# A change to a kernel

A Trainium2 kernel in Tile for eight cores. Each change is traced through the code before it is run; then its result is given, and at the end why.

## The inputs

From the reference program:

~~~python
kernel_name = 'mk_adj_preln_d2_adj_r2_e70964'
_drawn_inputs = setup_float32
def setup_float32(seed: int=0):
    np.random.seed(seed)
    _w = jnp.asarray
    def _rec_inputs():
        import jax
        import jax.numpy as jnp
        _gk = jax.random.key(0)
        x = -0.0005207 + 1.001 * jax.random.normal(jax.random.fold_in(_gk, 1), (4096, 128), jnp.float32)
        _a = jax.random.bernoulli(jax.random.fold_in(_gk, 2), 0.00195312, (4096, 4096))
        _a = jnp.logical_or(_a, jnp.swapaxes(_a, -1, -2))
        _a = jnp.logical_or(_a, jnp.eye(4096, dtype=bool))
        _af = _a.astype(jnp.float32)
        _af = _af * jax.random.uniform(jax.random.fold_in(_gk, 3), (4096, 4096), jnp.float32, 0.05, 2.05)
        adj = _af
        return (x, adj)
    x, adj = _rec_inputs()
    def _L0_gnn_setup():
        import jax, jax.numpy as jnp
        import numpy as np
        N = 4096
        D = 128
        CUTOFF = 1.0
        MU = 1.0
        SIGMA = 0.5
        def sensitivity(r, mu, sigma):
            return jnp.exp(-(1.0 / r - 1.0 / mu) ** 2 / (2.0 * sigma * sigma))
        key = jax.random.key(0)
        k_z, k_d, k_w = jax.random.split(key, 3)
        z = jax.random.normal(k_z, (N, D), dtype=jnp.float32)
        dist_matrix = jax.random.uniform(k_d, (N, N), dtype=jnp.float32) * 2.0 + 0.05
        W = jax.random.normal(k_w, (D, D), dtype=jnp.float32)
        B = jnp.zeros((D,), dtype=jnp.float32)
        return {'z': z, 'dist_matrix': dist_matrix, 'W': W, 'B': B}
    _L0_gnn_all = _L0_gnn_setup()
    _L0_gnn_in = {k: v for k, v in _L0_gnn_all.items() if k in ('W', 'B')}
    del _L0_gnn_all
    def _L1_gnn_setup():
        import jax, jax.numpy as jnp
        import numpy as np
        N = 4096
        D_IN = 128
        D_OUT = 128
        key = jax.random.key(0)
        k1, k2, k3 = jax.random.split(key, 3)
        x = jax.random.normal(k1, (N, D_IN), dtype=jnp.float32)
        adj = jax.random.uniform(k2, (N, N), dtype=jnp.float32)
        W = jax.random.normal(k3, (D_OUT, D_IN), dtype=jnp.float32) * (1.0 / np.sqrt(D_IN))
        return {'x': x, 'adj': adj, 'W': W}
    _L1_gnn_all = _L1_gnn_setup()
    _L1_gnn_in = {k: v for k, v in _L1_gnn_all.items() if k in ('W',)}
    del _L1_gnn_all
    return {'x': x, 'adj': adj, 'L0_gnn_W': _L0_gnn_in['W'], 'L0_gnn_B': _L0_gnn_in['B'], 'L1_gnn_W': _L1_gnn_in['W']}
def setup_float32(seed=0):
    import zlib
    import numpy as np
    out = dict(_drawn_inputs(seed))
    spreads = {'L0_gnn_B': (0.0, 0.435)}
    factors = {}
    for name, (base, spread) in spreads.items():
        noise = np.random.default_rng([zlib.crc32(name.encode()), seed]).standard_normal(out[name].shape)
        drawn = base * np.exp(spread * noise) if base else spread * noise
        out[name] = jnp.asarray(drawn.astype(out[name].dtype))
    for name, factor in factors.items():
        out[name] = (out[name] * factor).astype(out[name].dtype)
    return out
def setup_inputs():
    return {k: jnp.asarray(v).astype(jnp.bfloat16) for k, v in setup_float32(0).items()}
~~~

## The kernel

This version passes the check below.

~~~python
import math
from contextlib import ExitStack
import concourse.bass as bass
from concourse import mybir
from concourse.libnrt import get_dma_mask_from_physical, logical_to_physical_core_id
BF = mybir.dt.bfloat16
F16 = mybir.dt.float16
F32 = mybir.dt.float32
I16 = mybir.dt.int16
U16 = mybir.dt.uint16
AF = mybir.ActivationFunctionType
OP = mybir.AluOpType
ET = mybir.EngineType
ALL = [list(range(8))]
CH = 4
NCH = 8
W = CH * 512
EPS = 1e-5
GSCALE = math.sqrt(math.pi) / 2.0
ONE = 0x3F80
LOW = 0x3E00
PIECES = ((0, 1), (2, 3))
EARLY = (1, 1, 1)
PAIRS = (0, 1)
ORDER = """
    heat:T heat:T d0:V heat:T heat:T a0:V heat:T stats:V heat:T p0:G heat:T d1:V deg1:T rs:A a1:V
    heat:T ln0:A hn:V heat:T p1:G deg2:T ex0:A d2:V a2:V deg0:T hT:A ia01:G p2:V ln1:A hm:T d3:V
    deg3:T ia00:V ex1:A a3:V heat:T q2:G sq0:A d4:V deg4:T ia11_0:G ia10_0:V a4:V heat:T heat:T p3:V
    ln2:A p4:G eg0:A d5:V deg5:T a5:V heat:T q3:V heat:T p5:G q4:V ex2:A d6:V deg6:T msg:A a6:V
    ln3:A heat:T ln4:A heat:T p6:V q5:G ex3:A deg7:T d7:V ex4:A q6:V ip3_0:G ln5:A a7:V heat:T ln6:A
    heat:T p7:V rdy:G ex5:A heat:T heat:T ex6:A q7:V heat:T ip2_0:V ln7:A ip6_1:G ia31_0:V arrive:D
    heat:T dsb:V ex7:A heat:T ia30_0:V ip6_0:G dct:T ia20_0:V ia11_1:V ia21_0:V g1_0:A ia61_0:G
    ia60_0:V ip5_1:V ip4_0:V ip7_0:V g23_0:A ip4_1:G m1_0:T ia40_0:V ia71_0:V m0:T ia70_0:V ia41_0:G
    ip5_0:V ia10_1:V g67_0:A ip2_1:V m23_0:T ia50_0:G ia51_0:V ip3_1:V ia41_1:V heat:T ia61_1:V
    ia21_1:G dcc:V g45_0:A ip7_1:V m67_0:T ia20_1:V diag:G ia60_1:V ia31_1:V heat:T ia51_1:V
    ia30_1:V ia71_1:G g1_1:A m45_0:T ia50_1:V xT:V g23_1:A dinv:G heat:T xa:V ia70_1:V xm:T heat:T
    ia40_1:G xb:V heat:T g67_1:A vm:T m1_1:T xt:V xp:G m23_1:T xz:V g45_1:A m67_1:T o:T m45_1:T
"""
def input_shard_spec():
    rows = ("core_a", "core_b", "hbm")
    return {"x": (rows, None), "adj": (rows, None)}
def kernel(tc, ins, outs):
    nc = tc.nc
    x, adj, w0, b0, w1 = (ins[k] for k in ("x", "adj", "L0_gnn_W", "L0_gnn_B", "L1_gnn_W"))
    out = outs[0]
    V, S, G, T = nc.vector, nc.scalar, nc.gpsimd, nc.tensor
    with (
        tc.sbuf_pool(name="sb", bufs=1) as sb,
        tc.sbuf_pool(name="wk", bufs=2) as wk,
        tc.psum_pool(name="pa", bufs=1) as pa,
        tc.psum_pool(name="pm", bufs=2) as pm,
        tc.psum_pool(name="pl", bufs=1) as pl,
        tc.manual_schedule(engines={ET.Activation, ET.DVE, ET.PE, ET.Pool, ET.SP}),
        ExitStack() as stack,
    ):
        msg_all = sb.tile([128, 8, 4, 128], BF, name="msg_all")
        z_all = [sb.tile([128, 8, 128], BF, name=f"z_all{b}") for b in range(4)]
        o_all = [sb.tile([128, 8, len(g), 128], BF, name=f"o_all{q}") for q, g in enumerate(PIECES)]
        shared = [msg_all[:]] + [z[:] for z in z_all] + [o[:] for o in o_all]
        xn = sb.tile([128, 4, 128], BF, name="xn")
        at_all = sb.tile([128, NCH * W + 512], BF, name="at_all")
        at = [at_all[:, c * W:(c + 1) * W].rearrange("p (k i) -> p k i", k=CH) for c in range(NCH)]
        w0s = sb.tile([128, 128], BF, name="w0s")
        w1s = sb.tile([128, 128], BF, name="w1s")
        b0s = sb.tile([1, 128], BF, name="b0s")
        S.dma_start(out=xn[:], in_=x[:, :].rearrange("(b p) d -> p b d", p=128))
        S.preload_act_table_set("natural_log_exp_and_others")
        flips = []
        for c in range(NCH):
            flips.append(nc.sync.dma_start_transpose(out=at[c], in_=adj[:, c * 512:(c + 1) * 512]))
            if c == 4:
                nc.sync.dma_start(out=w0s[:], in_=w0[:, :])
                nc.sync.dma_start(out=b0s[:], in_=b0[:].rearrange("(o d) -> o d", o=1))
        nc.sync.dma_start(out=w1s[:], in_=w1[:, :])
        pid = G.partition_id()
        ident = sb.tile([128, 128], BF, name="ident")
        G.memset(ident[:], 1.0)
        G.affine_select(out=ident[:], in_=ident[:], compare_op=OP.is_equal, fill=0.0, base=0, pattern=[[-1, 128]], channel_multiplier=1)
        ident32 = sb.tile([128, 128], F32, name="ident32")
        G.tensor_copy(ident32[:], ident[:])
        cmat = sb.tile([128, 128], BF, name="cmat")
        V.memset(cmat[:], 0.0)
        ones = sb.tile([128, 128], BF, name="ones")
        V.memset(ones[:], 1.0)
        mean_bf = sb.tile([128, 1], BF, name="mean_bf")
        V.memset(mean_bf[:], 1.0 / 128)
        mean_f = sb.tile([128, 1], F32, name="mean_f")
        V.memset(mean_f[:], 1.0 / 128)
        bias = sb.tile([128, 4], F32, name="bias")
        V.memset(bias[:, 0:1], -math.sqrt(2.0))
        V.memset(bias[:, 1:2], -1.0)
        V.memset(bias[:, 2:3], -math.log(GSCALE))
        V.memset(bias[:, 3:4], -2.0 - math.log(GSCALE))
        half = sb.tile([128, 4], F32, name="half")
        V.memset(half[:], -0.5)
        st = sb.tile([128, 4, 6], F32, name="st")
        mv = sb.tile([128, 4, 2], F32, name="mv")
        rs = sb.tile([128, 4], F32, name="rs")
        hn = sb.tile([128, 4, 128], BF, name="hn")
        hT = sb.tile([128, 4, 128], BF, name="hT")
        msg = sb.tile([128, 4, 128], BF, name="msg")
        xT = sb.tile([128, 512], BF, name="xT")
        w1T = sb.tile([128, 128], BF, name="w1T")
        dsb = sb.tile([128, 512], F32, name="dsb")
        dc = sb.tile([128, 8], F32, name="dc")
        dinv = sb.tile([128, 4], F32, name="dinv")
        deg_ps = pa.tile([128, 512], F32, name="deg_ps", tag="deg")
        agg_ps = [pa.tile([128, 256], F32, name=f"agg_ps{h}", tag=f"agg{h}") for h in range(2)]
        p1s, p2s, lns, vs, ips = ({} for _ in range(5))
        aa = sb.tile([128, NCH, CH, 512], BF, name="aa")
        hps, mps, dcp = [], [], []
        link = {}
        heat = pl.tile([128, 512], F32, name="heat", tag="l2")
        def warm(n):
            for _ in range(n):
                T.matmul(heat[:], lhsT=ident[:], rhs=ident[:, None, :].broadcast_to([128, 4, 128]), start=True, stop=True)
        def evac(E, out, in_, relu=False):
            if E is S:
                S.activation(out=out, in_=in_, func=AF.Relu) if relu else S.copy(out, in_)
            elif relu:
                V.tensor_scalar(out=out, in0=in_, scalar1=0.0, scalar2=None, op0=OP.max)
            else:
                V.tensor_copy(out, in_)
        def exchange(dst, src, k, how):
            cc, sems = link["cc"], link["sems"]
            cc.remote_dma_broadcast_einops(dst[:], src, remote_sem=sems[k], repeat=how)
            cc.wait_inc(sems[k], 16, acquire=[dst[:]])
        warm(8)
        xps = []
        def t_stats(E):
            xps.append(pl.tile([128, 4, 128], BF, name="xps", tag="l0"))
            for b in range(4):
                T.transpose(xps[0][:, b, :], xn[:, b, :], ident[:])
            warm(2)
            for b in range(4):
                V.bn_stats(out=st[:, b, :], in_=xn[:, b, :])
            for b in range(4):
                V.bn_aggr(out=mv[:, b, :], in_=st[:, b, :])
            V.tensor_scalar(out=rs[:], in0=mv[:, :, 1], scalar1=EPS, scalar2=None, op0=OP.add)
        def t_rs(E):
            S.activation(out=rs[:], in_=rs[:], func=AF.Ln)
            S.activation(out=rs[:], in_=rs[:], func=AF.Exp, scale=-0.5)
        def t_hn(E):
            for b in range(4):
                V.tensor_scalar(out=hn[:, b, :], in0=xn[:, b, :], scalar1=mv[:, b, 0:1], scalar2=rs[:, b:b + 1], op0=OP.subtract, op1=OP.mult)
            V.tensor_scalar(out=cmat[:], in0=ident[:], scalar1=-1.0 / 128, scalar2=None, op0=OP.add)
            hps.append(pm.tile([128, 4, 128], BF, name="hps", tag="m"))
            for b in range(4):
                T.transpose(hps[0][:, b, :], hn[:, b, :], ident[:])
        def t_hT(E):
            evac(E, hT[:], hps[0][:], relu=True)
        def t_msg(E):
            evac(E, msg[:], mps[0][:])
        def t_xT(E):
            evac(E, xT[:], xps[0][:].rearrange("p b d -> p (b d)"))
        def t_rdy(E):
            cc = link["cc"] = stack.enter_context(tc.collective(replica_groups=ALL, shared_outs=shared, sems=9))
            link["sems"] = cc.sems
            for sig in cc.barrier_signals:
                for f in flips:
                    tc.add_manual_dep(sig, f.ins.name, mybir.DependencyInfo(mybir.DependencyClass.Sync, mybir.DependencyReason.DATA), reason="transposes first")
            exchange(msg_all, msg[:], 0, "R p b d -> S p R b d")
        def own(b):
            return slice(256 * (b // 2) + b % 2, 256 * (b // 2) + 256, 2)
        wpp = []
        def t_dsb(E):
            V.tensor_scalar(out=dsb[:], in0=deg_ps[:], scalar1=1.0, scalar2=None, op0=OP.add)
        def t_dct(E):
            wpp.append(pl.tile([128, 128], BF, name="wps", tag="l1"))
            T.transpose(wpp[0][:], w1s[:], ident[:])
            dcp.append(pm.tile([128, 8], F32, name="dc_ps", tag="m"))
            dc_ps = dcp[0]
            for b in range(4):
                T.matmul(dc_ps[:, b:b + 1], lhsT=dsb[:, b * 128:(b + 1) * 128], rhs=mean_f[:], start=True, stop=True)
            for b in range(4):
                T.matmul(dc_ps[:, 4 + b:5 + b], lhsT=dsb[:, own(b)], rhs=mean_f[:], start=True, stop=True)
        def t_dcc(E):
            V.tensor_copy(w1T[:], wpp[0][:])
            V.tensor_copy(dc[:], dcp[0][:])
        def t_hm(E):
            mps.append(pm.tile([128, 4, 128], F32, name="mps", tag="m"))
            for b in range(4):
                T.matmul(mps[0][:, b, :], lhsT=hT[:, b, :], rhs=w0s[:], start=True, stop=False)
                T.matmul(mps[0][:, b, :], lhsT=ones[0:1, :], rhs=b0s[:], start=False, stop=True)
        def t_d(E, c):
            d = aa[:, c]
            if E is S:
                S.activation(out=d.bitcast(I16), in_=at[c].bitcast(I16), func=AF.Copy, bias=-float(ONE))
            else:
                V.tensor_scalar(out=d.bitcast(I16), in0=at[c].bitcast(I16), scalar1=-ONE, scalar2=None, op0=OP.add)
        tally = []
        def t_deg(E, c):
            for k in range(CH):
                tally.append(k)
                T.matmul(deg_ps[:], lhsT=ones[:], rhs=at[c][:, k, :], start=len(tally) == 1, stop=len(tally) == CH * NCH)
        def t_a(E, c):
            a = aa[:, c]
            V.tensor_scalar(out=a.bitcast(U16), in0=a.bitcast(U16), scalar1=0x10000 + LOW - ONE, scalar2=ONE - 0x10000, op0=OP.max, op1=OP.add)
        def t_p(E, c):
            p1 = p1s[c] = wk.tile([128, 2, 512], F16, name="p1", bufs=8)
            E.tensor_tensor(out=p1[:], in0=aa[:, c, 0:2, :], in1=aa[:, c, 2:4, :], op=OP.mult)
        def t_q(E, c):
            p2 = p2s[c] = wk.tile([128, 512], F16, name="p2", bufs=8)
            E.tensor_tensor(out=p2[:], in0=p1s[c][:, 0, :], in1=p1s[c][:, 1, :], op=OP.mult)
        def t_ln(E, c):
            if c in PAIRS:
                ln = lns[c] = wk.tile([128, 2, 512], F32, name="lnp", bufs=1)
                S.activation(out=ln[:], in_=p1s[c][:], func=AF.Ln)
            else:
                ln = lns[c] = wk.tile([128, 512], F32, name="ln", bufs=2)
                S.activation(out=ln[:], in_=p2s[c][:], func=AF.Ln)
        def t_ex(E, c):
            if c in PAIRS:
                v = ips[c] = wk.tile([128, 2, 512], F16, name="ip", bufs=8)
            else:
                v = vs[c] = wk.tile([128, 512], F16, name="v", bufs=8)
            S.activation(out=v[:], in_=lns[c][:], func=AF.Exp, scale=-1.0)
        def cols(h):
            return slice(0, 512) if h is None else slice(256 * h, 256 * h + 256)
        def size(h):
            return 512 if h is None else 256
        def t_ip(E, c, h=None):
            if c not in ips:
                ips[c] = wk.tile([128, 2, 512], F16, name="ip", bufs=8)
            i = cols(h)
            E.tensor_tensor(out=ips[c][:, :, i], in0=vs[c][:, None, i].broadcast_to([128, 2, size(h)]), in1=p1s[c][:, :, i], op=OP.mult)
        def t_ia(E, c, t, h=None):
            i = cols(h)
            a = aa[:, c, (t if c in PAIRS else 1 - t)::2, i]
            E.tensor_tensor(out=a.bitcast(F16), in0=ips[c][:, t, None, i].broadcast_to([128, 2, size(h)]), in1=a, op=OP.mult)
        def t_g(E, cs, h=None):
            g = aa[:, cs[0]:cs[-1] + 1:max(1, cs[-1] - cs[0]), :, cols(h)]
            S.activation(out=g, in_=g.bitcast(F16), func=AF.Derivative_Erf, scale=math.sqrt(2.0), bias=bias[:, 0:1])
        def t_sq(E, c):
            u = aa[:, c].bitcast(F16)
            if E is S:
                S.activation(out=u, in_=u, func=AF.Square, bias=bias[:, 1:2])
            else:
                V.tensor_scalar(out=u, in0=u, scalar1=-1.0, scalar2=None, op0=OP.add)
                V.tensor_tensor(out=u, in0=u, in1=u, op=OP.mult)
        def t_eg(E, c):
            S.activation(out=aa[:, c], in_=aa[:, c].bitcast(F16), func=AF.Exp, scale=-2.0, bias=bias[:, 2:3])
        count = [0, 0]
        def gather(cs, h):
            for e in (0, 1) if h is None else (h,):
                for c in cs:
                    for k in range(CH):
                        count[e] += 1
                        T.matmul(agg_ps[e][:], lhsT=msg_all[:, c, (k + 2) % CH, :], rhs=aa[:, c, k, cols(e)], start=count[e] == 1, stop=count[e] == CH * NCH)
        x1b = sb.tile([128, 512], BF, name="x1b")
        xcb = sb.tile([128, 256], BF, name="xcb")
        sq1 = sb.tile([128, 512], BF, name="sq1")
        h1 = sb.tile([128, 512], BF, name="h1")
        tt = [sb.tile([128, 2], F32, name=f"t{q}") for q in range(2)]
        ss = [sb.tile([128, 2], F32, name=f"s{q}") for q in range(2)]
        z = [sb.tile([128, 128], BF, name=f"z{b}") for b in range(4)]
        xc = {}
        def chain_a(q):
            i = cols(q)
            V.scalar_tensor_tensor(out=x1b[:, i], in0=agg_ps[q][:], scalar=GSCALE, in1=xT[:, i], op0=OP.mult, op1=OP.add)
        def chain_m(q):
            i = cols(q)
            for j in range(1 + q):
                xc[q, j] = pm.tile([128, 256], F32, name=f"xc{q}{j}", tag="m")
                T.matmul(xc[q, j][:], lhsT=cmat[:], rhs=x1b[:, i], start=True, stop=True)
        def chain_b(q):
            i = cols(q)
            if q == 0:
                V.tensor_copy(xcb[:], xc[0, 0][:])
                V.tensor_tensor(out=sq1[:, i], in0=xcb[:], in1=xcb[:], op=OP.mult)
                V.tensor_scalar(out=h1[:, i], in0=xcb[:], scalar1=0.0, scalar2=None, op0=OP.max)
            else:
                S.activation(out=sq1[:, i], in_=xc[1, 0][:], func=AF.Square)
                V.tensor_scalar(out=h1[:, i], in0=xc[1, 1][:], scalar1=0.0, scalar2=None, op0=OP.max)
        zps, vps = {}, {}
        def chain_v(q, between=lambda: None):
            var_ps = vps[q] = pm.tile([128, 2], F32, name=f"var{q}", tag="m")
            z_ps = zps[q] = pm.tile([128, 2, 128], F32, name=f"zp{q}", tag="m")
            for b in range(2):
                T.matmul(var_ps[:, b:b + 1], lhsT=sq1[:, 256 * q + 128 * b:256 * q + 128 * b + 128], rhs=mean_bf[:], start=True, stop=True)
            between()
            for b in range(2):
                T.matmul(z_ps[:, b, :], lhsT=h1[:, 256 * q + 128 * b:256 * q + 128 * b + 128], rhs=w1T[:], start=True, stop=True)
        def chain_c(q):
            V.scalar_tensor_tensor(out=tt[q][:], in0=vps[q][:], scalar=EPS, in1=dc[:, 2 * q:2 * q + 2], op0=OP.add, op1=OP.mult)
        def chain_d(q):
            if q == 0:
                G.tensor_tensor(out=ss[q][:], in0=tt[q][:], in1=half[:, 0:2], op=OP.pow)
            else:
                S.activation(out=tt[q][:], in_=tt[q][:], func=AF.Ln)
                S.activation(out=ss[q][:], in_=tt[q][:], func=AF.Exp, scale=-0.5)
        def chain_e(q):
            for j in range(2):
                b = 2 * q + j
                V.tensor_scalar(out=z[b][:], in0=zps[q][:, j, :], scalar1=ss[q][:, j:j + 1], scalar2=None, op0=OP.mult)
                exchange(z_all[b], z[b][:], 1 + b, "R p d -> S p R d")
        x1n = []
        def residual(q):
            if q == 0:
                x1n.append(pa.tile([128, 4, 128], BF, name="x1n", tag="deg"))
            for b in (2 * q, 2 * q + 1):
                T.transpose(x1n[0][:, b, :], x1b[:, own(b)], ident[:])
        def t_diag(E):
            diag = at_all[:, bass.ds(pid * W, W + 512)].rearrange("p (k i) -> p k i", k=CH)[:, :, 0:128]
            G.tensor_tensor(out=diag, in0=diag, in1=ident[:, None, :].broadcast_to([128, CH, 128]), op=OP.add)
        def t_dinv(E):
            G.tensor_tensor(out=dinv[:], in0=dc[:, 4:8], in1=half[:], op=OP.pow)
        o_ps = []
        blocks = [(k, b) for k in (0, 1) for b in range(4)] + [(k, b) for g in ((0, 1), (2, 3)) for k in (2, 3) for b in g]
        def spread(n):
            if not o_ps:
                o_ps.extend(pl.tile([128, 128], F32, name=f"o_ps{b}", tag=f"l{b}") for b in range(3))
                o_ps.append(pa.tile([128, 128], F32, name="o_ps3", tag="agg0"))
            for _ in range(n):
                k, b = blocks.pop(0)
                for c in range(8):
                    T.matmul(o_ps[b][:], lhsT=at[c][:, k, own(b)], rhs=z_all[k][:, c, :], start=(k == 0 and c == 0), stop=(k == 3 and c == 7))
        plain = {
            "stats": t_stats, "rs": t_rs, "hn": t_hn, "hT": t_hT, "msg": t_msg, "xT": t_xT, "rdy": t_rdy,
            "dsb": t_dsb, "dcc": t_dcc, "diag": t_diag, "dinv": t_dinv,
            "dct": t_dct, "hm": t_hm, "arrive": lambda E: None,
            "xm": lambda E: chain_m(0), "vm": lambda E: chain_v(0), "xa": lambda E: chain_a(0), "xb": lambda E: chain_b(0), "xt": lambda E: chain_c(0),
            "xp": lambda E: chain_d(0), "xz": lambda E: (chain_e(0), residual(0)),
        }
        chunked = {"d": t_d, "deg": t_deg, "a": t_a, "p": t_p, "q": t_q, "ln": t_ln, "ex": t_ex, "sq": t_sq, "eg": t_eg}
        for word in ORDER.split():
            name, eng = word.split(":")
            E = {"V": V, "A": S, "G": G, "T": T, "D": None}[eng]
            body, _, tail = name.partition("_")
            kind = body.rstrip("0123456789")
            num = [int(ch) for ch in body[len(kind):]]
            h = int(tail) if tail else None
            if kind == "heat":
                warm(1)
            elif kind == "o":
                spread(1)
            elif kind == "m":
                gather(num, h)
            elif kind in plain:
                plain[kind](E)
            elif kind == "ia":
                t_ia(E, *num, h)
            elif kind == "ip":
                t_ip(E, *num, h)
            elif kind == "g":
                t_g(E, num, h)
            else:
                chunked[kind](E, *num)
        S.preload_act_table_set("natural_log_exp_and_others")
        chain_a(1)
        spread(EARLY[0])
        chain_m(1)
        chain_b(1)
        spread(EARLY[1])
        chain_v(1, lambda: spread(EARLY[2]))
        chain_c(1)
        chain_d(1)
        chain_e(1)
        spread(len(blocks) - 8)
        residual(1)
        spread(8)
        where = {b: (q, j) for q, g in enumerate(PIECES) for j, b in enumerate(g)}
        for b in range(4):
            rl = wk.tile([128, 128], F32, name="rl")
            S.activation(out=rl[:], in_=o_ps[b][:], func=AF.Relu, scale=dinv[:, b:b + 1])
            q, j = where[b]
            V.tensor_tensor(out=o_all[q][:, 0, j], in0=rl[:], in1=x1n[0][:, b, :], op=OP.add)
        orow = out[:, :].rearrange("(r g p b) d -> g p r b d", r=8, g=2, b=2)
        cc, sems = link["cc"], link["sems"]
        for arm in tc.SwitchCoreId([ET.Pool, ET.SP], n=256):
            base = arm.logical - arm.logical % 8
            phys = [logical_to_physical_core_id(base + r, arm.node_id_4) for r in range(8)]
            me = arm.logical % 8
            for k in range(4) if me else ():
                q, j = where[k]
                slot = 5 + 2 * q + me // 4
                cc.remote_dma(
                    o_all[q][:, me, j],
                    o_all[q][:, 0, j],
                    remote_sem=sems[slot],
                    pid=phys[0] % 8,
                    routing_id=arm.pa.rid,
                    dma_engine_mask=get_dma_mask_from_physical(phys[me], phys[0]),
                )
            if me == 0:
                count = [get_dma_mask_from_physical(p, phys[0]).bit_count() for p in phys]
                for q in range(2):
                    for k, ranks in enumerate((slice(0, 4), slice(4, 8))):
                        cc.wait_inc(sems[5 + 2 * q + k], 2 * sum(count[max(1, 4 * k):4 * k + 4]), acquire=[o_all[q][:, ranks]])
                        nc.sync.dma_start(out=orow[q][:, ranks], in_=o_all[q][:, ranks])
~~~

## The check

Each version is built for the chip and then run in the instruction-level simulator with its race detector on. The run must end, and the outputs must be finite and agree with the reference within bounds. A version can fail by a data race, a semaphore race, a deadlock, NaN or inf, wrong values, a read of memory that it has not written, or a refusal by the build. The simulator fills memory that was never written with NaN and refuses most reads of bytes that still belong to an earlier tile. Tile gives a tile its slot at its first write; tiles of one tag take their slots in the order in which the code first writes them, while other ready work may be reordered; a deadlock over slots is found when the kernel is built. The race detector takes semaphore waits and drains, with what follows from them, as order. Queue order serves between TensorE's matmuls and transposes, except in the row-tile case below; on another engine it does not order a compute instruction's write after an earlier compute instruction's read, whatever the distance. It also counts as data races, when nothing orders them, two engines on one PSUM bank and 32-partition quadrant, reads included; two matmuls from different row tiles of one tiling mode into one bank and quadrant; and two Pool instructions in which different Q7 cores both read or both write the same 16 partitions, the cores being counted from each operand's start partition. A wait on an engine's compute instruction covers its earlier compute instructions. Most reads of SBUF or PSUM bytes last written under another tensor's name are refused, padding included.

## Change 1, to the kernel above

~~~diff
--- before.py
+++ after.py
@@ -23,18 +23,18 @@
 EARLY = (1, 1, 1)
 PAIRS = (0, 1)
 ORDER = """
-    heat:T heat:T d0:V heat:T heat:T a0:V heat:T stats:V heat:T p0:G heat:T d1:V deg1:T rs:A a1:V
-    heat:T ln0:A hn:V heat:T p1:G deg2:T ex0:A d2:V a2:V deg0:T hT:A ia01:G p2:V ln1:A hm:T d3:V
-    deg3:T ia00:V ex1:A a3:V heat:T q2:G sq0:A d4:V deg4:T ia11_0:G ia10_0:V a4:V heat:T heat:T p3:V
-    ln2:A p4:G eg0:A d5:V deg5:T a5:V heat:T q3:V heat:T p5:G q4:V ex2:A d6:V deg6:T msg:A a6:V
-    ln3:A heat:T ln4:A heat:T p6:V q5:G ex3:A deg7:T d7:V ex4:A q6:V ip3_0:G ln5:A a7:V heat:T ln6:A
-    heat:T p7:V rdy:G ex5:A heat:T heat:T ex6:A q7:V heat:T ip2_0:V ln7:A ip6_1:G ia31_0:V arrive:D
-    heat:T dsb:V ex7:A heat:T ia30_0:V ip6_0:G dct:T ia20_0:V ia11_1:V ia21_0:V g1_0:A ia61_0:G
-    ia60_0:V ip5_1:V ip4_0:V ip7_0:V g23_0:A ip4_1:G m1_0:T ia40_0:V ia71_0:V m0:T ia70_0:V ia41_0:G
-    ip5_0:V ia10_1:V g67_0:A ip2_1:V m23_0:T ia50_0:G ia51_0:V ip3_1:V ia41_1:V heat:T ia61_1:V
-    ia21_1:G dcc:V g45_0:A ip7_1:V m67_0:T ia20_1:V diag:G ia60_1:V ia31_1:V heat:T ia51_1:V
-    ia30_1:V ia71_1:G g1_1:A m45_0:T ia50_1:V xT:V g23_1:A dinv:G heat:T xa:V ia70_1:V xm:T heat:T
-    ia40_1:G xb:V heat:T g67_1:A vm:T m1_1:T xt:V xp:G m23_1:T xz:V g45_1:A m67_1:T o:T m45_1:T
+    heat:T heat:T d0:V heat:T heat:T a0:V heat:T stats:V heat:T p0:G heat:T heat:T d1:V rs:A a1:V
+    ln0:A hn:V p1:G deg2:T ex0:A d2:V a2:V heat:T hT:A heat:T ia01:G ia00:V ln1:A hm:T d3:V deg3:T
+    p2:V ex1:A a3:V heat:T q2:G sq0:A deg4:T d4:V p3:G a4:V deg0:T ia10_0:V ln2:A p4:V heat:T eg0:A
+    d5:V heat:T ia11_1:G heat:T a5:V heat:T q4:V heat:T p5:G q3:V ln4:A deg6:T d6:V ln3:A a6:V ex2:A
+    deg5:T msg:A p6:V q5:G ex4:A deg1:T d7:V ex3:A q6:V rdy:G ln5:A deg7:T a7:V ln6:A p7:V ex5:A
+    ip3_0:G heat:T arrive:D ex6:A heat:T q7:V ip4_0:V heat:T ln7:A ip5_0:G ip2_0:V heat:T ia41_0:V
+    ex7:A heat:T ia21_0:V ia20_0:V ia30_0:G ia31_0:V m0:T ip6_0:V ia51_0:V ia40_0:G g23_0:A dsb:V
+    heat:T ip7_1:V dct:T ia11_0:G ia50_0:V ip7_0:V ip6_1:V g45_0:A ia70_0:V ip2_1:G ia61_0:V
+    ia71_0:V m23_0:T ia60_0:V ia71_1:G ip4_1:V ia20_1:V g67_0:A m45_0:T ip5_1:V ia61_1:V ia50_1:G
+    ia10_1:V heat:T ip3_1:V ia31_1:V ia60_1:G g1_0:A m67_0:T ia70_1:V xT:V g1_1:A diag:G ia21_1:V
+    m1_0:T ia30_1:V heat:T ia41_1:V g23_1:A xa:V ia51_1:G xm:T heat:T xb:V heat:T dcc:V vm:T g67_1:A
+    xt:V ia40_1:V m23_1:T xp:G dinv:G xz:V m1_1:T g45_1:A m67_1:T o:T m45_1:T
 """
 def input_shard_spec():
     rows = ("core_a", "core_b", "hbm")
@@ -204,10 +204,10 @@
             E.tensor_tensor(out=p2[:], in0=p1s[c][:, 0, :], in1=p1s[c][:, 1, :], op=OP.mult)
         def t_ln(E, c):
             if c in PAIRS:
-                ln = lns[c] = wk.tile([128, 2, 512], F32, name="lnp", bufs=1)
+                ln = lns[c] = wk.tile([128, 2, 512], F32, name="lnp", bufs=2)
                 S.activation(out=ln[:], in_=p1s[c][:], func=AF.Ln)
             else:
-                ln = lns[c] = wk.tile([128, 512], F32, name="ln", bufs=2)
+                ln = lns[c] = wk.tile([128, 512], F32, name="ln", bufs=4)
                 S.activation(out=ln[:], in_=p2s[c][:], func=AF.Ln)
         def t_ex(E, c):
             if c in PAIRS:
@@ -384,7 +384,9 @@
                 )
             if me == 0:
                 count = [get_dma_mask_from_physical(p, phys[0]).bit_count() for p in phys]
-                for q in range(2):
-                    for k, ranks in enumerate((slice(0, 4), slice(4, 8))):
+                for q, parts in enumerate(((slice(0, 4), slice(4, 8)), (slice(1, 4), slice(4, 8)))):
+                    if q == 1:
+                        nc.sync.dma_start(out=orow[1][:, 0:1], in_=o_all[1][:, 0:1])
+                    for k, ranks in enumerate(parts):
                         cc.wait_inc(sems[5 + 2 * q + k], 2 * sum(count[max(1, 4 * k):4 * k + 4]), acquire=[o_all[q][:, ranks]])
                         nc.sync.dma_start(out=orow[q][:, ranks], in_=o_all[q][:, ranks])
~~~

### Trace

1. The hunks, in order.
 - `ORDER`: a new sequence of words. It touches the order of the V, A, G and T queues, among others the tags "m", "l0", "l1", "l2", "deg", and the tiles p1, p2, lnp, ln, ip, v.
 - `t_ln`: "lnp" goes from bufs=1 to 2 and "ln" from 2 to 4.
 - The tail for `me == 0`: for q=1 the first rank is stored separately by `nc.sync.dma_start(out=orow[1][:, 0:1], in_=o_all[1][:, 0:1])`, and the first remaining slice becomes `slice(1, 4)`, used in both the `acquire` and the store.

2. Space. "lnp" is [128,2,512] F32, 4096 B, so one more is 4 KiB. "ln" is 2048 B, so two more are 4 KiB. Growth is 8 KiB.
 Sum per partition, in bytes. msg_all 8192; z_all 4×2048 = 8192; o_all 2×4096 = 8192; xn 1024; at_all (8·2048+512)·2 = 33792; w0s, w1s and b0s 768; ident 256; ident32 512; cmat and ones 512; hn, hT, msg, xT 4096; w1T 256; dsb 2048; aa 32768; x1b 1024, xcb 512, sq1 1024, h1 1024; z 1024; small tiles about 1 KiB with padding. That is near 106 KiB.
 wk: p1 8×2048 = 16384, p2 8×1024 = 8192, lnp 8192, ln 8192, ip 8×2048 = 16384, v 8×1024 = 8192, rl 2×512 = 1024: 66560. The total is about 171 KiB, against about 208 KiB usable. It fits.

3. Does every word survive, once each? By chunk in the new list:
 - d0 and a0 precede stats; d1, a1, d2, a2, d3, a3, d4, a4, d5, a5, d6, a6, d7, a7 are present.
 - deg2, deg3, deg4, deg0, deg6, deg5, deg1, deg7: eight words, 32 matmuls, so start falls on deg2's first and stop on deg7's last. `tally` counts by trace order, so any permutation is sound.
 - p0 G, p1 G, p2 V, p3 G, p4 V, p5 G, p6 V, p7 V: eight. q2 G, q4 V, q3 V, q5 G, q6 V, q7 V: six.
 - ln0, ln1, ln2, ln4, ln3, ln5, ln6, ln7 and ex0, ex1, ex2, ex4, ex3, ex5, ex6, ex7: eight each.
 - ip3_0, ip4_0, ip5_0, ip2_0, ip6_0, ip7_1, ip7_0, ip6_1, ip2_1, ip4_1, ip5_1, ip3_1: twelve halves, complete.

4. The ia words, needing chunk 0 t=1 only and chunk 1 both t. `t_ia` takes `t::2` for c in PAIRS and `1 - t` otherwise.
 ia01 and ia00 are whole. Chunk 1: ia10_0, ia11_1, ia11_0, ia10_1, complete. Chunk 2: ia21_0, ia20_0, ia20_1, ia21_1. Chunk 3: ia30_0, ia31_0, ia31_1, ia30_1. Chunk 4: ia41_0, ia40_0, ia41_1, ia40_1. Chunk 5: ia51_0, ia50_0, ia50_1, ia51_1. Chunk 6: ia61_0, ia60_0, ia61_1, ia60_1. Chunk 7: ia70_0, ia71_0, ia71_1, ia70_1. All complete.

5. Is each producer traced before its reader? ia01 on G follows ex0; ia00 on V too. sq0 comes after both, then eg0. ia10_0 follows ex1. ln2 follows q2 (p2 precedes it). p4 precedes q4, p3 precedes q3, and ln4 follows q4, ln3 follows q3. ex2 comes after `ln3:A`, with lns[2] still live.
 ip3_0 needs ex3: earlier. ip4_0 needs ex4: earlier. ip5_0 needs ex5: earlier. ip2_0 follows ex2. ia41_0 follows ip4_0; ia21_0, ia20_0 follow ip2_0; ia30_0 and ia31_0 follow ip3_0. ip6_0 follows ex6; ia51_0 follows ip5_0. ia50_0 likewise. ip7_1 and ip7_0 follow ex7. ia70_0, ia71_0 follow ip7_0; ia61_0, ia60_0 follow ip6_0. ia71_1 follows ip7_1. ia20_1 follows ip2_1, ia61_1 follows ip6_1, ia50_1 follows ip5_1, ia31_1 follows ip3_1, ia60_1 follows ip6_1, ia70_1 follows ip7_1, ia41_1 follows ip4_1.

6. g against ia. `t_g` takes chunks `cs[0]:cs[-1]+1:max(1, cs[-1]-cs[0])`. g23_0 needs ia20_0, ia21_0, ia30_0, ia31_0: all four stand before it. g45_0 needs ia40_0, ia41_0, ia51_0, ia50_0: ia50_0 is just before. g67_0 needs ia60_0, ia61_0, ia70_0, ia71_0: before. g1_0 needs ia10_0, ia11_0: before. g1_1 needs ia10_1 and ia11_1: before. g23_1 needs ia20_1, ia31_1, ia21_1, ia30_1: the last two stand after diag and m1_0, before g23_1. g67_1 needs ia61_1, ia60_1, ia71_1, ia70_1: before. g45_1 needs ia41_1, ia51_1, ia50_1, ia40_1: ia40_1 stands after xt, g45_1 later. Good.

7. Gathers. m0 has h=None and reads chunk 0 both halves, after eg0, and it follows arrive and rdy, as `exchange` writes msg_all. count[0]: m0 4, m23_0 12, m45_0 20, m67_0 28, m1_0 32, so stop falls on m1_0, and xa comes later. count[1]: m0 4, m23_1 12, m1_1 16, m67_1 24, m45_1 32, last word; chain_a(1) follows. m23_0 after g23_0; m45_0 after g45_0; m67_0 after g67_0; m1_0 after g1_0: in order. m1_1 follows g1_1, m67_1 follows g67_1, m45_1 follows g45_1.

8. Pool tags in PSUM. "m" with 2 slots: hps (hn), mps (hm), dc_ps (dct), xc00 (xm), var0 and zp0 (vm), then xc10, xc11, var1, zp1. dc_ps takes hps's slot, read by hT; xc00 takes mps's slot, read by msg, far earlier. var0 takes the slot of xc00, which `xb:V` reads. The new order is `xm:T heat:T xb:V heat:T dcc:V vm:T`: dcc precedes vm. zp0 takes dc_ps's, read by dcc, earlier on V. Does a cycle arise, with xb waiting on something after vm? xb needs only xm. None.
 vm also reads w1T, written in dcc, before vm. chain_c reads dc from dcc: xt is later. dinv follows dcc: `dinv:G` is after. Before the change dcc stood earlier, so this is the nearest margin, and it holds.

9. "l0" and "l1": xps is read by xT; o_ps0 takes l0 at `o:T`, after xT. wps in l1 is read by dcc; o_ps1 is first written in the o spread after it. heat in "l2": o_ps2 takes it at block (0,2), once EARLY runs; the last heat word stands before `o`. "agg0" goes to o_ps3 after xa reads agg_ps[0]; xa is traced earlier. x1n takes "deg" at xz: deg_ps is read by dsb alone, before. dsb follows deg7: yes.

10. Could the `o` word's z_all wait stall? It reads z_all[0] after xz's exchange; spread(1) is one block, k=0, b=0. m45_1 follows in the PE queue; its g45_1 does not depend on PE after `o`, and z arrival needs peers' xz, which needs only earlier work. So no cycle. m67_1 precedes `o` in the same way as in the base list.

11. rdy on G: `barrier_signals` wait on every flip. The msg word comes before `p6:V q5:G ... rdy:G`. Is rdy before d7's transposes in effect? It waits for flips already issued on SP with no dependence on Pool. Closed. On Pool, ip3_0 and later words wait behind rdy. `arrive:D` emits nothing.

12. diag: `at_all[:, bass.ds(pid * W, W + 512)]` writes columns of any chunk, with range 0 to 8W+512. Its readers before it are deg and d, all traced long before. With `pid * W` up to 7W, the view reaches 8W+512, exactly the buffer. Its Pool neighbours are ia50_1/ia60_1 before and ia51_1 after, on aa, not at. `spread` comes after diag, at `o`. Does diag touch the never-written tail of 512 columns? The `[:, :, 0:128]` slice of a W+512 span rearranged with k=CH gives a stride of 640: k=3 starts at 1920 and ends at 2048, so the tail is untouched, and the line is not changed.

13. Are two Pool neighbours a fault by cores? Every Pool operand starts at partition 0 across 128 partitions, so each core handles its own 16. ia11_1:G and ia30_0:G write aa and read ip, p1 on the same footing. Pool `t_ip` G writes half an ip tile that a V word writes elsewhere: ip3_0 on G and ip3_1 on V, disjoint halves of one tile; Tile orders by its tracked accesses.

14. Slot order for wk. p1, p2, ip, v have eight slots each: ip tiles are c=0..7, eight; v six. lnp holds c=0 and 1 with two slots, so no reuse. ln with four: order 2, 4, 3, 5, 6, 7; 6 takes slot of 2, read by ex2, and 7 takes slot of 4, read by ex4, both earlier on ACT: `ex2:A` is before msg, ex4 before ln5. No deadlock.

15. `t_ex` writes `ips[0]`, `ips[1]`, before `t_ia` needs them. Is p1 consumed? ip tiles read p1 for c≥2 only.

16. PSUM bank questions. Each PSUM tile is padded to a bank, so tiles never share; agg_ps halves are separate tags. xT's read of xps versus T writes elsewhere: different banks. Slots: pa 3 (deg, agg0, agg1), pm 2, pl 3: 8 banks, unchanged.

17. The tail. Before, for q=1 the first wait was for ranks 0..3 with acquire over `o_all[1][:, 0:4]`. Count: `sum(count[max(1, 0):4])` covers ranks 1..3, unchanged, and rank 0 is local. So does `slice(1, 4)` cover what arrives? Yes: `o_all[q][:, me, j]` for me=1..3, each with two j. Rank 0's bytes: for core 0 they are written by `V.tensor_tensor(out=o_all[q][:, 0, j], ...)`, both j for q=1 (b=2, 3), in the same name, before the switch. The new DMA reads them with a dependency on V, which Tile generates.

18. Could a peer's remote write land in rank 0's slot of core 0? Peers write `me` ≥ 1, so no. `enumerate(parts)` keeps k = 0, 1, so slots 5+2q+k are 5..8 and the sums `4*k` unchanged: `sems=9` suffices. Destination `orow[1][:, 0:1]` and `[:, 1:4]`, `[:, 4:8]` tile the eight ranks. Shape [128,1,2,128] on both sides. Is the shared buffer readable without an acquire? The region 0 of q=1 is last written locally on this core; no remote write targets it.

19. Does the new DMA sit behind q=0's waits? Yes, it follows the q=0 loop in the SP stream, and its own data depend on V only. On the other arms, remote DMAs read o_all[q][:, 0, j] locally as before.

20. ACT table sets: Derivative_Erf in g and Ln/Exp: after eg0 all ln/ex precede g23_0; ex7 precedes it. The preload returns afterwards for chain_d(1).

21. Weighing. No fault is met. The riskiest new accesses are `dcc:V` moved next to `vm:T`, closed by its standing before vm in the "m" rotation, and the unacquired read of `o_all[1][:, 0:1]`, closed by the local writes at `o_all[q][:, 0, j]` and by peers using `me` ≥ 1. The forecast is a pass.

Verdict before the run: it passes the check (chance of passing: 85 in 100).

### Result

The version passed the check.

## Why change 1 passed

A near version deadlocked:

~~~text
concourse.bass_interp.DeadlockException: Deadlock detected!
Tile ln_317 (needed by I-318, InstActivation from kernel.py::211) is waiting for a slot of tag 'ln' (without tag= or offset=, a tile's tag is its name) of pool 'wk' (bufs=2); all of that tag's slots are held by ln_291, ln_310.
If the tiles on a line above must be live at the same time, raise bufs= for their tag or give some of them another tag.
Core 0, ins I-321, InstActivation from kernel.py::217 deadlocked waiting for instruction I-318, InstActivation from kernel.py::211 to start in instruction I-321
[cut]
~~~

From that version to this one:

~~~diff
--- before.py
+++ after.py
@@ -205,8 +205,8 @@
         def t_ln(E, c):
             if c in PAIRS:
-                ln = lns[c] = wk.tile([128, 2, 512], F32, name="lnp", bufs=1)
+                ln = lns[c] = wk.tile([128, 2, 512], F32, name="lnp", bufs=2)
                 S.activation(out=ln[:], in_=p1s[c][:], func=AF.Ln)
             else:
-                ln = lns[c] = wk.tile([128, 512], F32, name="ln", bufs=2)
+                ln = lns[c] = wk.tile([128, 512], F32, name="ln", bufs=4)
                 S.activation(out=ln[:], in_=p2s[c][:], func=AF.Ln)
         def t_ex(E, c):
~~~

Tile's order on ACT is fixed by `tc.manual_schedule`, and the new `ORDER` puts `ln2:A`, then `ln4:A`, then `ln3:A` ahead of `ex2:A`. Three "ln" tiles must therefore be live at once, and only an `ex` word, the reader, can free a slot. With `bufs=2` the third tile could never get one: its slot waits for `ex2`, which stands behind it on the same queue.

The near version's run shows that deadlock. "Tile ln_317 ... is waiting for a slot of tag 'ln'", held by ln_291 and ln_310, likely those of chunks 3, 2 and 4. I-321, likely `ex2`, waits for I-318 to start. Only the `bufs=` values separate the two versions.

`bufs=4` on "ln" prevents it. The tiles come in the order 2, 4, 3, 5, 6, 7. Chunk 5 can take the fourth slot; 6 and 7 can reuse those of 2 and 4, whose `ex2:A` and `ex4:A` come earlier. The code's order needs three slots; no run with three is shown. In the kernel before the change `ex2:A` stood before `ln3:A ... ln4:A`, so two slots were enough. "lnp" never had two live tiles, since `ex0:A` precedes `ln1:A`.

The rule comes from the message and the build's slot rule: a tag's slots must cover the tiles live together in a fixed queue order.

On a chip. No chip run of this version is shown, and a pass in the simulator leaves that open.

The trace in hindsight. The forecast was right. Step 14 decided it: four "ln" slots for the order 2, 4, 3, 5, 6, 7; step 5 had noted `ex2` after `ln3`.

False steps:
- Step 2, "near 106 KiB": its items total 106240 B, 103.75 KiB; with 66560 B, 168.75 KiB, not "about 171 KiB".
- Step 4, "needing chunk 0 t=1 only": `ia00` is there too.
- Step 6, "the last two stand after diag and m1_0": `ia21_1` stands before `m1_0`. "ia50_0 is just before": `ip7_0` and `ip6_1` come between.
- Step 9, "o_ps1 is first written in the o spread": `o` writes only block (0, 0); o_ps1 is first written by `spread(EARLY[0])`.
- Step 13, "write aa and read ip, p1": `t_ia` reads `ips[c]` and `aa`, not p1; only `t_ip` among the two reads p1.

The pass settles, in the build and the simulator, the doubts over `dcc`, the unacquired rank 0 store and slots.

To carry over. When a change reorders allocating and freeing words on one manually scheduled queue, count for each tag the most tiles live together at any point of that order, and compare that count with `bufs=`.
